# A change to a kernel

A Trainium2 kernel in raw Bass. Each change is traced through the code before it is run; then its result is given, and at the end why.

## The inputs

From the reference program:

~~~python
kernel_name = 'mk_perceiver_d1_seqx_r2_f409d2'
~~~

The reference program's inputs, by name, type and shape:

~~~text
x: float32 [32, 32, 1024]
ctx_2048: float32 [32, 257, 1024]
mask_BxS2_bk0: bool [32, 257]
L0_attn_Wq: float32 [1024, 1024]
L0_attn_Wk: float32 [1024, 1024]
L0_attn_Wv: float32 [1024, 1024]
L0_attn_Wo: float32 [1024, 1024]
L0_ffn_w_gate: float32 [4096, 1024]
L0_ffn_w_up: float32 [4096, 1024]
L0_ffn_w_down: float32 [1024, 4096]
~~~

## The kernel

This version passes the check below. Parts that the changes do not touch are left out, as marked.

~~~python
from contextlib import ExitStack
import concourse.bass as bass
from concourse import mybir
ALU = mybir.AluOpType
ACT = mybir.ActivationFunctionType
AX = mybir.AxisListType
F32 = mybir.dt.float32
F32R = mybir.dt.float32r
U8 = mybir.dt.uint8
P = 128
B, S, D, M = 32, 32, 1024, 257
MB = M // P * P
MT = MB // P
NT = B * S // P
BT = P // S
KD = D // P
HALF = 512
UNIT = 2048
H, DK = 16, 64
HG = 4
NG = H // HG
FT = HG * DK // P
# ... lines 23 to 28 left out
RING = 3
KP = KD // 2
SC, PT, RO = 4, 5, 6
# ... lines 32 to 43 left out
def build(nc, x_in, ctx_in, w_in, block_in, mask_in, ext_in, ext_t_in, turned_in, out):
    stack = ExitStack()
    with stack:
# ... lines 47 to 50 left out
        def sb_at(name, over, at, shape, dt=F32):
            return nc.alloc_sbuf_tensor_at(name, shape, dt, offset=offsets[over] + at)
# ... lines 53 to 57 left out
        causal = sb(stack, "causal", [P, S])
# ... lines 59 to 76 left out
        xt = sb(a, "xt", [P, KD, P])
        pT = sb(a, "pT", [P, MT, P])
        ext_row = [sb(a, f"ext_row{i}", [P, D]) for i in range(2)]
        extT = sb(a, "extT", [P, KD, B])
# ... lines 81 to 91 left out
        xT_hi = [None, sb(stack, "xT_hi1", [P, KD, HALF], F32R)]
        xT_lo = [None, sb(stack, "xT_lo1", [P, KD, HALF], F32R)]
        xT_hi[0] = sb(stack, "xT_hi0", [P, KD, HALF], F32R)
        xT_lo[0] = sb(stack, "xT_lo0", [P, KD, HALF], F32R)
# ... lines 96 to 100 left out
        qT = sb(s, "qT", [P, FT, NT * P])
        kT = sb(s, "kT", [P, FT, NT * P])
        v = sb(s, "v", [P, NT, HG * DK])
        att_pair = sb(s, "att_pair", [P, 2, 2, 2, S])
        att_p_pair = sb(s, "att_p_pair", [P, 2, HG, S])
        att_z_pair = sb(s, "att_z_pair", [P, 2, HG, P])
        att_neg_pair = sb(s, "att_neg_pair", [P, 2, HG])
        att_sum_pair = sb(s, "att_sum_pair", [P, 2, HG])
        att_inv_pair = sb(s, "att_inv_pair", [P, 2, HG])
        oT_hi_pair = [sb(s, f"oT_hi{i}", [P, 2, FT, P], F32R) for i in range(2)]
        oT_lo_pair = [sb(s, f"oT_lo{i}", [P, 2, FT, P], F32R) for i in range(2)]
        att = [att_pair[:, i] for i in range(2)]
        att_p = [att_p_pair[:, i] for i in range(2)]
        att_z = [att_z_pair[:, i] for i in range(2)]
# ... lines 115 to 117 left out
        oT_hi = [oT_hi_pair[t // 2 % 2][:, t % 2] for t in range(NT)]
        oT_lo = [oT_lo_pair[t // 2 % 2][:, t % 2] for t in range(NT)]
# ... lines 120 to 134 left out
        b_hi = [sb_at(f"b_hi{i}", o, at, [P, BLK], F32R) for i, (o, at) in enumerate(block_at)]
        b_lo = [sb_at(f"b_lo{i}", o, at + 2 * KB, [P, BLK], F32R) for i, (o, at) in enumerate(block_at)]
        raw_at = [("spare", 0), ("spare", 2 * KB), ("spare", 4 * KB), ("xn0", 2 * KB), ("w_lo2", 0), ("w_lo2", 2 * KB)]
        blk = [sb_at(f"blk{i}", o, at, [P, BLK]) for i, (o, at) in enumerate(raw_at)]
# ... lines 139 to 144 left out
        ps = stack.enter_context(nc.psum_tensor("ps", [P, 8, HALF], F32))
# ... lines 146 to 190 left out
        v_done = sem("v_done")
        q_kept = sem("q_kept")
        k_kept = sem("k_kept")
        v_kept = sem("v_kept")
        att_done = sem("att_done")
        att_read = sem("att_read")
        att_top_ready = sem("att_top_ready")
        att_exp = sem("att_exp")
        att_turned = sem("att_turned")
        z_zero = sem("z_zero")
        pv_done = sem("pv_done")
        oT_hi_done = sem("oT_hi_done")
        oT_ready = sem("oT_ready")
# ... lines 204 to 219 left out
        block_hi = sem("block_hi")
        block_lo = sem("block_lo")
        product_done = sem("product_done")
        part_kept = sem("part_kept")
        up_added = sem("up_added")
        c_done = sem("c_done")
        gate_silu = sem("gate_silu")
        hid_summed = sem("hid_summed")
        hid_diff = sem("hid_diff")
        hid_hi = sem("hid_hi")
        hid_lo = sem("hid_lo")
        hid_lo_late = sem("hid_lo_late")
        pair_done = sem("pair_done")
        third_done = sem("third_done")
        def sg(half):
            return xn[0][:, half * HALF:(half + 1) * HALF]
        def gf(half):
            return xn[1][:, half * HALF:(half + 1) * HALF]
        block = stack.enter_context(nc.Block())
        def by_act(c):
            return 2 if c % KP == 2 else 3
        def by_pe(c):
            return (c // KP, c % KP) not in LOADED
        def turned_before(c):
            return sum(by_pe(i) for i in range(c))
        def act_before(c):
            return sum(by_act(i) for i in range(c) if by_pe(i))
        def dve_before(c):
            return turned_before(c) * BT - act_before(c)
        ROW_BANKS = (6, 6, 0, 2, 6, 2, 6, 2)
        LAST_READOUT = 0
        def next_bank(t):
            return RO if t < NT - 1 else 2
        def row_buffer(t):
            return xn[0 if t and t % 2 == 0 else 1]
# ... lines 255 to 266 stand in the diff
        PARTS = ((0, 0), (1, 1), (1, 0), (0, 1))
        Y = 4
        X = 0
        DOWN_BANKS = (X, Y, X, Y, X, Y, X)
        DOWN_STARTS = (True, True, False, True, False, False, False)
        ADD_TO = ((0, 0), (0, 0), (0, 1), (1, 1), (1, 1), (0, 1), (1, 0))
        ADDED_TWICE = {1: 0, 4: 3, 5: 2}
        def part_of_x(place, q):
            half, col = ADD_TO[place]
            return x[:, half * 4 + 2 * q:half * 4 + 2 * q + 2, col * HALF:(col + 1) * HALF]
        def added(c, place, q):
            return c * ADDS + (FIRST_ADDED - ADDS + 2 * place + q + 1 + (place == 6 and q == 1))
        def w_slot(n):
            return (n if n < 14 else 14 + 2 * (n - 14)) % BLOCK_SLOTS
        def h_slot(k):
            return (15 + 2 * k) % BLOCK_SLOTS
        def raw_of(unit, i):
            return (4 * unit + i) % RAW_SLOTS
        def raw_count(c, unit, i):
            return ((c - 1) * 2 + (1 + (4 * unit + i) // RAW_SLOTS)) * 16
        def hidden(tensor, part):
            i, j = part
            return tensor[:, i, j * HALF:(j + 1) * HALF]
        FIRST_HIDDEN = (0, 2, 1, 3)
        def token_tile(halves, t):
            return halves[t // 4][:, :, t % 4 * P:(t % 4 + 1) * P]
        @block.sync
        def _(sync):
            def context(t, h, b):
                return sync.dma_start(ctx[t % RING][:, b, h, :, :], ctx_in[(t * 2 + h) * BT + b])
            def tile(t):
                sync.dma_start(x[:, t, :], x_in[:, t, :]).then_inc(x_full[t % 4], 16)
                for h in range(2):
                    for b in range(BT):
                        context(t, h, b).then_inc(ctx_full[t % RING][h], 16)
            def loaded(t):
# ... lines 303 to 386 left out
            for place in (1, 4, 5, 6):
                half, col = ADD_TO[place]
                cols = slice(col * HALF, (col + 1) * HALF)
# ... lines 390 to 395 left out
        def _(pool):
# ... lines 397 to 402 left out
            for b in range(BT):
                q = slice(b * S, (b + 1) * S)
                pool.wait_ge(const_done, 4 + b)
                pool.affine_select(out=causal[q, :], in_=causal[q, :], compare_op=ALU.is_ge,
                                   fill=CAUSAL_FILL, base=0, pattern=[[-1, S]],
# ... lines 408 to 423 left out
            def weights(slot, pair, wslot):
                pool.wait_ge(hi_done, pair + 1)
                pool.tensor_tensor(w_lo[wslot][:, :], raw[slot][:, :], w_hi[wslot][:, :].bitcast(F32),
                                   ALU.subtract).then_inc(split_done[slot], 1)
# ... lines 428 to 437 left out
            def first_queries(parts):
                pool.wait_ge(hi_done, 1)
                for part in parts:
                    cols = slice(part * HALF, (part + 1) * HALF)
                    ins = pool.tensor_tensor(w_lo[0][:, cols], raw[0][:, cols],
                                             w_hi[0][:, cols].bitcast(F32), ALU.subtract)
                    if part == 3:
                        ins.then_inc(split_done[0], 1)
            def add_extra(t):
                pool.wait_ge(ext_weighted, t + 1)
                for half in range(2):
                    cols = slice(half * HALF, (half + 1) * HALF)
# ... lines 450 to 483 left out
            def first_gate(parts):
                for part in parts:
                    cols = slice(part * HALF, (part + 1) * HALF)
                    ins = pool.tensor_tensor(w_lo[0][:, cols], raw[0][:, cols],
                                             w_hi[0][:, cols].bitcast(F32), ALU.subtract)
# ... lines 489 to 501 left out
            def block_split(c, n, src):
                pool.wait_ge(block_hi, (c - 1) * WB + (n + 1))
                slot = w_slot(n)
                pool.tensor_tensor(b_lo[slot][:, :], src[:, :], b_hi[slot][:, :].bitcast(F32),
                                   ALU.subtract).then_inc(block_lo, 1)
            def hidden_split(c, k, src):
                pool.wait_ge(hid_hi, (c - 1) * HB + (k + 1))
                pool.tensor_tensor(b_lo[h_slot(k)][:, :], src, b_hi[h_slot(k)][:, :].bitcast(F32),
                                   ALU.subtract).then_inc(hid_lo_late, 1)
# ... lines 511 to 514 left out
            def unit(c, u):
# ... lines 516 to 524 left out
                combine(s_sum, s_sum, a11, ALU.subtract)
                combine(a21, a11, a21, ALU.subtract)
# ... lines 527 to 529 left out
                combine(s_sum, a12, s_sum, ALU.subtract)
# ... lines 531 to 533 left out
            def down_unit(c):
# ... lines 535 to 539 left out
                combine(s_sum, b12, b11, ALU.subtract)
                block_split(c, 15, b21)
                pool.wait_ge(sum_done, (c - 1) * 12 + 9)
                combine(t_sum, b22, s_sum, ALU.subtract)
                combine(b12, b22, b12, ALU.subtract)
                block_split(c, 16, t_sum)
                split_before(c, 17)
                combine(t_sum, b21, t_sum, ALU.subtract)
# ... lines 548 to 559 left out
            def hidden_sum(dst, one, other):
                pool.tensor_tensor(dst, one, other, ALU.subtract).then_inc(hid_diff, 1)
# ... lines 562 to 569 left out
        def _(act):
            act.dma_start(extT[:, :, :], ext_t_in).then_inc(ext_t_full, 16)
            def next_turned(t):
                act.wait_ge(next_psum, t + 1)
                act.activation(flat(xt[:, 0:4, :]), ps[:, next_bank(t), :], ACT.Copy).then_inc(next_act_done, 1)
            def first_context(b):
                for j in range(2):
                    act.wait_ge(c_psum, 2 * b + j + 1)
                    act.activation(cT[j][:, b, :, 0:MB],
                                   ps[:, FIRST_BANKS[j][b], :].rearrange("p (e m) -> p e m", e=2), ACT.Copy)\
                        .then_inc(c_act_done, 1)
            def context(t, j, batches=range(BT)):
# ... lines 582 to 584 left out
                for b in batches:
# ... lines 586 to 588 left out
                    act.activation(cT[c % RING][:, b, :, 0:MB], ps[:, b, :].rearrange("p (e m) -> p e m", e=2), ACT.Copy)\
# ... lines 590 to 594 left out
            def probabilities(t):
                act.wait_ge(pt_psum, t + 1)
                act.activation(flat(pT[:, :, :]), ps[:, PT, 0:MB], ACT.Copy).then_inc(pt_ready, 1)
            def weigh_extra(t):
# ... lines 599 to 601 left out
                act.activation(row[:, :], row[:, :], ACT.Copy, scale=prob_ext[:, 0:1]).then_inc(ext_weighted, 1)
# ... lines 603 to 612 left out
            def row_hi(t):
                act.wait_ge(xt_psum, t + 1)
                act.activation(token_tile(xT_hi, t), tile_psum(ps, ROW_BANKS[t]), ACT.Copy)\
                    .then_inc(xt_hi_done, 1)
            def weights(slot, use, wslot):
                act.wait_ge(raw_full[slot], (use + 1) * 16)
                act.activation(w_hi[wslot][:, :], raw[slot][:, :], ACT.Copy).then_inc(hi_done, 1)
# ... lines 620 to 672 left out
                    act.wait_ge(xt_psum, NT + t - 1)
                act.activation(xn[t % 2][:, :], x[:, t, :], ACT.Identity, bias=shift[:, t, :],
                               scale=rstd[:, t, :]).then_inc(xn_ready, 1)
            def turned_hi(n, t):
                act.wait_ge(xt_psum, NT + t + 1)
                act.activation(token_tile(xT_hi, t), tile_psum(ps, TURN_BANKS[t]), ACT.Copy)\
                    .then_inc(xt_hi_done, 1)
            def keep_queries(g, j):
                act.wait_ge(q_done, g * 4 + (j + 1))
                act.activation(qT[:, j % 2, (j // 2) * HALF:(j // 2 + 1) * HALF],
                               ps[:, Q_BANKS[j], :], ACT.Copy, scale=DK ** -0.5).then_inc(q_kept, 1)
            def group(g, last=False):
                def exps(st):
                    act.wait_ge(att_top_ready, g * 8 + (st + 1))
                    rowsof = flat3(att[st % 2])
                    for h in range(HG):
                        ins = act.activation(att_p[st % 2][:, h, :], rowsof[:, h * S:(h + 1) * S], ACT.Exp,
                                             bias=att_neg[st % 2][:, h:h + 1],
                                             accum_out=att_sum[st % 2][:, h:h + 1])
                    ins.then_inc(att_exp, 1)
                def keep_values(t):
                    act.wait_ge(v_done, g * 8 + (t + 1))
                    act.activation(v[:, t, :], ps[:, 5, tile_cols(t)], ACT.Copy).then_inc(v_kept, 1)
                def exps_pair(i):
                    act.wait_ge(att_top_ready, g * 8 + 2 * (i + 1))
                    for t in range(2):
                        rowsof = flat3(att[t])
                        for h in range(HG):
                            ins = act.activation(att_p[t][:, h, :], rowsof[:, h * S:(h + 1) * S], ACT.Exp,
                                                 bias=att_neg[t][:, h:h + 1],
                                                 accum_out=att_sum[t][:, h:h + 1])
                    ins.then_inc(att_exp, 2)
                def keep_values_pair(i):
                    act.wait_ge(v_done, g * 8 + 2 * (i + 1))
                    act.activation(flat(v[:, 2 * i:2 * i + 2, :]), ps[:, VALUE_BANKS[i], :], ACT.Copy)\
# ... lines 708 to 715 stand in the diff
                act.wait_ge(k_done, g * 4 + 4)
                pair_split(g, 3)
                if not last:
                    keep_values_pair(0)
                    exps_pair(0)
                    keep_values_pair(1)
                    keep_values_pair(2)
                    keep_heads_pair(0)
                    exps_pair(1)
                    keep_values_pair(3)
                    pair_split(g, 4)
                    keep_heads_pair(1)
                    exps_pair(2)
                    keep_heads_pair(2)
                    exps_pair(3)
                    keep_queries(g + 1, 0)
                    keep_heads_pair(3)
                    keep_queries(g + 1, 1)
                    act.wait_ge(wo_done, (g + 1) * (NT * 2))
                    pair_split(g, 5)
                    return
                keep_values(0)
                def keep_heads(t):
                    act.wait_ge(pv_done, g * 8 + (t + 1))
                    act.activation(flat(oT_hi[t]), ps[:, 4, tile_cols(t)], ACT.Copy)\
                        .then_inc(oT_hi_done, 1)
                for st in range(NT + 1):
                    if last and st >= 4:
                        turned_hi(2, st - 4)
                    if last and st == NT - 1:
                        keep_heads(st - 1)
                        normalise(2, st - 3)
                    if 2 <= st < NT and not (last and st == NT - 1):
                        keep_heads(WITH_SCORES[st])
                    if st < NT:
# ... lines 751 to 776 left out
            def first_hidden(n):
# ... lines 778 to 782 left out
                act.activation(h_hi[:, k, half * HALF:(half + 1) * HALF], gf(half), ACT.Copy)\
                    .then_inc(h_hi_done, 1)
            def turned_sum_hi(n, dst, src):
                act.wait_ge(t_raw, n)
                act.activation(dst, src, ACT.Copy).then_inc(t_hi_done, 1)
            def block_high(c, n):
# ... lines 789 to 797 left out
                act.activation(b_hi[w_slot(n)][:, :], src[:, :], ACT.Copy).then_inc(block_hi, 1)
# ... lines 799 to 802 left out
            def hidden_high(c, k):
# ... lines 804 to 811 left out
                act.activation(b_hi[h_slot(k)][:, :], src, ACT.Copy).then_inc(hid_hi, 1)
            def keep(c, u, i):
# ... lines 814 to 816 left out
                act.activation(kept[i][:, :], ps[:, Y, :], ACT.Copy).then_inc(part_kept, 1)
# ... lines 818 to 892 left out
        def _(pe):
# ... lines 894 to 897 left out
            def turn(src, banks):
                for k in range(KD):
                    mm = pe.transpose(ps[:, banks + k // 4, (k % 4) * P:(k % 4 + 1) * P],
                                      src[:, k * P:(k + 1) * P], ident[:, :])
                return mm
# ... lines 903 to 912 left out
            def first_context():
                for b in range(BT):
                    pe.wait_ge(first_full[0][b], 16)
                    for j in range(2):
                        for e in range(2):
                            at = (2 * j + e) * P
                            for m in range(MT):
                                mm = pe.transpose(ps[:, FIRST_BANKS[j][b], e * MB + m * P:e * MB + (m + 1) * P],
                                                  ctx[0][:, b, 0, m, at:at + P], ident[:, :])
                        mm.then_inc(c_psum, 1)
                    for i in range(FILLERS[b]):
                        pe.transpose(ps[:, SC, 0:P], ident[:, :], ident[:, :])
            def context(t, j, batches=range(BT)):
# ... lines 926 to 931 left out
                for b in batches:
                    if t == 0 and j % 2 == 0:
                        pe.wait_ge(first_full[j // 2][b], 16)
                    if before is not None:
# ... lines 936 to 943 left out
                    for e in range(2):
                        at = (2 * j + e) % 4 * P
                        for m in range(MT):
                            mm = pe.transpose(ps[:, b, e * MB + m * P:e * MB + (m + 1) * P],
                                              ctx[t % RING][:, b, j // 2, m, at:at + P], ident[:, :])
                    mm.then_inc(c_psum, 1)
            def scores_of(t, j):
# ... lines 951 to 962 left out
                for e in range(2):
                    k = 2 * j + e
                    for b in range(BT):
                        q = slice(b * S, (b + 1) * S)
                        mm = pe.matmul(ps[q, SC, 0:M], xt[:, k, q], cT[c % RING][:, b, e, 0:M],
                                       start=(k == 0), stop=(k == KD - 1))
                mm.then_inc(scores_done, 1)
            def probabilities(t):
                pe.wait_ge(exp_done, t + 1)
                for m in range(MT):
                    mm = pe.transpose(ps[:, PT, m * P:(m + 1) * P], prob[:, m * P:(m + 1) * P], ident[:, :])
                mm.then_inc(pt_psum, 1)
            def readout(t):
# ... lines 976 to 984 left out
                bank = RO if t < NT - 1 else LAST_READOUT
                for h in range(2):
                    for m in range(MT):
                        for b in range(BT):
                            q = slice(b * S, (b + 1) * S)
                            mm = pe.matmul(ps[q, bank + h, :], pT[:, m, q], ctx[t % RING][:, b, h, m, :],
                                           start=(m == 0), stop=(m == MT - 1), skip_group_check=True)
                mm.then_inc(readout_done, 1)
# ... lines 993 to 1020 left out
                    probabilities(t)
                    context(t + 1, 2)
                else:
                    context(1, 1, range(0, 2))
                    probabilities(0)
                    context(1, 1, range(2, 4))
                readout(t)
                if t == 0:
                    context(1, 2)
                scores_of(t + 1, 0)
                scores_of(t + 1, 1)
                context(t + 1, 3)
                if t == 5:
                    turn_rows(0)
                if t == 6:
                    turn_rows(1)
                scores_of(t + 1, 2)
                if t == 6:
                    turn_rows(2)
                scores_of(t + 1, 3)
            turn_rows(3)
            turn_rows(4)
            probabilities(NT - 1)
            readout(NT - 1)
            turn_rows(5)
            def norm_tile(n, t):
                pe.wait_ge(xn_ready, NT + t + 1)
                if TURN_AFTER[t] is not None:
                    pe.wait_ge(xt_ready, NT + TURN_AFTER[t] + 1)
                turn(xn[t % 2], TURN_BANKS[t]).then_inc(xt_psum, 1)
            def stationary(slot, unit, k):
                at = (unit * KD + k) * P
                return w_hi[slot][:, at:at + P], w_lo[slot][:, at:at + P]
            def tokens(k, at, n):
                half, at = at // HALF, at % HALF
                return xT_hi[half][:, k, at:at + n], xT_lo[half][:, k, at:at + n]
# ... lines 1057 to 1063 stand in the diff
                        mm = pe.matmul(ps[q, h % 2, at:at + S], qT[r, h // 2, own], kT[r, h // 2, own],
                                       start=True, stop=True)
                return mm
            def job(bank, pair, j, slices=range(KD), at=0, n=HALF):
                for k in slices:
                    mm = three(ps[:, bank, at:at + n], stationary(pair % 2, j % 2, k),
                               tokens(k, (j // 2) * HALF + at, n), start=(k == 0), stop=(k == KD - 1))
                return mm
            def group(g, last=False):
                for j in (2, 3):
                    job(Q_BANKS[j], 0, j).then_inc(q_done, 1)
                pe.wait_ge(split_done[1], g + 1)
                for j in range(2 * FT):
                    if j < 2:
                        pe.wait_ge(wo_free, g * 16 + (j + 1))
# ... lines 1079 to 1090 stand in the diff
                    return mm
                def attend(t):
                    for h in range(HG):
                        r = slice((h % 2) * DK, (h % 2 + 1) * DK)
                        at = t % 2 * FT * P + h // 2 * P
# ... lines 1096 to 1104 stand in the diff
                                       start=(f == 0), stop=(f == FT - 1))
                    mm.then_inc(wo_done, 2)
                if not last:
                    def values_pair(i):
                        if i == 0:
                            pe.wait_ge(q_kept, g * 4 + 4)
# ... lines 1111 to 1127 stand in the diff
                        if t == 0:
                            pe.wait_ge(att_read, g * 8 + 4)
                        elif t == 3:
                            pe.wait_ge(att_read, g * 8 + 6)
                        pe.wait_ge(oT_ready, g * 8 + 2 * (t // 2 + 1))
                        if t == 1:
# ... lines 1134 to 1140 stand in the diff
                    values_pair(2)
                    scores_pair(1)
                    attend_pair(0)
                    values_pair(3)
                    project_tile(0)
                    scores_pair(2)
                    attend_pair(1)
                    project_tile(1)
                    project_tile(2)
                    project_tile(3)
                    scores_pair(3)
                    attend_pair(2)
                    pe.wait_ge(split_done[0], g + 2)
                    pe.wait_ge(v_kept, (g + 1) * 8)
                    job(Q_BANKS[0], 0, 0).then_inc(q_done, 1)
                    project_tile(4)
                    project_tile(5)
                    attend_pair(3)
                    pe.wait_ge(att_read, (g + 1) * 8)
                    job(Q_BANKS[1], 0, 1).then_inc(q_done, 1)
                    project_tile(6)
                    project_tile(7)
                    return
                def values_one(t):
                    if t == 0:
                        pe.wait_ge(q_kept, g * 4 + 4)
                    else:
                        pe.wait_ge(v_kept, g * 8 + t)
                    values(t, 5).then_inc(v_done, 1)
                def scores_one(st):
                    if st:
                        pe.wait_ge(att_read, g * 8 + st)
                    else:
                        pe.wait_ge(k_kept, g * 4 + 4)
                    scores(g, st).then_inc(att_done, 1)
                def attend_one(t):
                    pe.wait_ge(att_turned, g * 8 + (t + 1))
                    if t == NT - 1:
                        pe.wait_ge(v_kept, g * 8 + (t + 1))
                    if t >= 1:
                        pe.wait_ge(oT_ready, g * 8 + t)
                    attend(t).then_inc(pv_done, 1)
                def project_one(t):
                    if t == 0:
                        pe.wait_ge(split_done[3], g + 1)
                    pe.wait_ge(oT_ready, g * 8 + (t + 1))
                    pe.wait_ge(wo_free, g * 16 + (2 * t + 2))
                    project(t, 6)
# ... lines 1189 to 1203 left out
                pe.wait_ge(att_read, (g + 1) * 8)
# ... lines 1205 to 1209 left out
                job(0, 0, 0, range(4, KD))
# ... lines 1211 to 1220 left out
            job(Q_BANKS[0], 0, 0).then_inc(q_done, 1)
# ... lines 1222 to 1224 left out
            job(Q_BANKS[1], 0, 1).then_inc(q_done, 1)
# ... lines 1226 to 1229 left out
            job(1, 0, 1, range(3, KD)).then_inc(gu_done, 1)
            def gate_up(c, k, half, first=False):
# ... lines 1232 to 1234 left out
                for u in range(2):
                    mm = job(2 * n + u, k, 2 * half + u)
                mm.then_inc(gu_done, 1)
            def down(c):
                pe.wait_ge(split_done[2], c + (ATT_USES + 1))
                for i in range(2 * NT):
# ... lines 1241 to 1249 left out
                    for k in range(2):
                        at = k * D + half * HALF
                        mm = three(ps[:, i % 8, :],
                                   (h_hi[:, k, t * P:(t + 1) * P], h_lo[:, k, t * P:(t + 1) * P]),
                                   (w_hi[2][:, at:at + HALF], w_lo[2][:, at:at + HALF]),
                                   start=(k == 0), stop=(k == 1))
                    mm.then_inc(down_done, 1)
# ... lines 1257 to 1269 left out
            def token_side(place, s):
                hi, lo, first = TOKENS[place]
                if first is None:
                    return hi[:, s * HALF:(s + 1) * HALF], lo[:, s * HALF:(s + 1) * HALF]
                return hi[:, first + s, :], lo[:, first + s, :]
            def unit(c, u):
                for place in range(7):
                    n = 7 * u + place
                    slot, bank = w_slot(n), Y + UNIT_BANKS[place]
# ... lines 1279 to 1298 left out
                    for s in range(4):
# ... lines 1300 to 1302 left out
                        for m, (a, b) in enumerate(((0, 0), (0, 1), (1, 0))):
                            mm = pe.matmul(ps[:, bank, :], stat[a], moving[b], start=first and m == 0,
                                           stop=(s == 3 and m == 2), skip_group_check=True)
                    mm.then_inc(product_done, 1)
            def down_unit(c):
                for place in range(7):
# ... lines 1309 to 1316 left out
                    for i in range(4):
# ... lines 1318 to 1321 left out
                        for m, (a, b) in enumerate(((0, 0), (0, 1), (1, 0))):
                            mm = pe.matmul(ps[:, DOWN_BANKS[place] + i, :], stat[a], moving[b],
                                           start=DOWN_STARTS[place] and m == 0, stop=m == 2,
                                           skip_group_check=True)
                        if i % 2:
                            mm.then_inc(pair_done, 1)
                        elif place == 6 and i == 2:
                            mm.then_inc(third_done, 1)
# ... lines 1330 to 1334 left out
        def _(dve):
# ... lines 1336 to 1353 left out
            def next_normalise(t):
# ... lines 1355 to 1357 left out
                dve.tensor_scalar(xn[0][:, :], x[:, t, :], mean_var_next[:, 0:1], rstd_next[:, :],
                                  ALU.subtract, ALU.mult).then_inc(next_ready, 1)
# ... lines 1360 to 1400 left out
            def add_readout(t):
# ... lines 1402 to 1404 left out
                bank = RO if t < NT - 1 else LAST_READOUT
                for half in range(2):
                    part = x[:, t, half * HALF:(half + 1) * HALF]
                    ins = dve.scalar_tensor_tensor(out=part, in0=ps[:, bank + half, :],
# ... lines 1409 to 1419 left out
            def row_lo(t):
                dve.wait_ge(xt_hi_done, t + 1)
                dve.tensor_tensor(token_tile(xT_lo, t), tile_psum(ps, ROW_BANKS[t]),
                                  token_tile(xT_hi, t).bitcast(F32), ALU.subtract).then_inc(xt_ready, 1)
# ... lines 1424 to 1459 left out
            row_lo(3)
            add_readout(NT - 1)
            row_lo(4)
            row_stats(NT - 1)
            row_lo(5)
            row_lo(6)
            row_lo(7)
            own = [0, 0]
            class at:
                base = 0
            def mark(ins):
                own[0] += 1
                ins.then_inc(dve_own, 1)
            def settle():
                dve.wait_ge(dve_own, at.base + own[0])
            def tile_stats(t):
                mark(both_stats(stats, t))
                settle()
                mark(dve.bn_aggr(mean_var[:, t, :], stats[:, :, :]))
                settle()
                dve.tensor_scalar(mean_var[:, t, 1:2], mean_var[:, t, 1:2], EPS, None, ALU.add)\
                    .then_inc(var_ready, 1)
            def turned_lo(n, t):
                dve.wait_ge(xt_hi_done, NT + t + 1)
                dve.tensor_tensor(token_tile(xT_lo, t), tile_psum(ps, TURN_BANKS[t]),
                                  token_tile(xT_hi, t).bitcast(F32), ALU.subtract).then_inc(xt_ready, 1)
            dve.memset(att_inv[0][:, :], 0.0).then_inc(wo_free, 2)
            def add_projected(g, t, bank=6):
                dve.wait_ge(wo_done, g * 16 + 2 * (t + 1))
                part = x[:, t, :].rearrange("p (e n) -> p e n", e=2)
                dve.tensor_tensor(part, ps[:, bank:bank + 2, :], part, ALU.add).then_inc(wo_free, 2)
            def group(g, last=False):
                for j in range(2 * FT):
                    dve.wait_ge(k_done, g * 4 + (j + 1))
                    dve.tensor_copy(kT[:, j % 2, (j // 2) * HALF:(j // 2 + 1) * HALF], ps[:, K_BANKS[j], :])\
# ... lines 1495 to 1501 stand in the diff
                                             ALU.add)
                def mask_scores(st):
                    two = st % 2
                    dve.wait_ge(att_done, g * 8 + (st + 1))
                    masked(st).then_inc(att_read, 1)
                    dve.wait_ge(att_read, g * 8 + (st + 1))
                    dve.tensor_reduce(att_neg[two][:, :],
                                      flat3(att[two]).rearrange("p (h k) -> p h k", h=HG), AX.X,
                                      ALU.max, negate=True).then_inc(att_top_ready, 1)
                def turn_probabilities(st):
                    two = st % 2
                    dve.wait_ge(att_exp, g * 8 + (st + 1))
                    mark(dve.reciprocal(att_inv[two][:, :], att_sum[two][:, :]))
                    settle()
                    mark(dve.tensor_tensor(att_p[two][:, :, :], att_p[two][:, :, :],
                                           att_inv[two][:, :].unsqueeze(2).broadcast_to([P, HG, S]),
                                           ALU.mult))
                    settle()
                    for b in range(BT):
                        q = slice(b * S, (b + 1) * S)
                        ins = dve.transpose(att_z_pair[q, two, :, b * S:(b + 1) * S], att_p_pair[q, two, :, :])
                    ins.then_inc(att_turned, 1)
                def heads_lo(t):
                    dve.wait_ge(oT_hi_done, g * 8 + (t + 1))
                    dve.tensor_tensor(flat(oT_lo[t]), ps[:, 4, tile_cols(t)], flat(oT_hi[t]).bitcast(F32),
# ... lines 1527 to 1532 stand in the diff
                    dve.tensor_reduce(att_neg_pair[:, :, :].rearrange("p t h -> p (t h)"),
                                      att_pair[:, :, :, :, :].rearrange("p t a b k -> p (t a b) k"), AX.X,
                                      ALU.max, negate=True).then_inc(att_top_ready, 2)
                def turn_pair(i):
                    inverse = att_inv_pair[:, :, :].rearrange("p t h -> p (t h)")
                    probs = att_p_pair[:, :, :, :].rearrange("p t h k -> p (t h) k")
                    zeros = att_z_pair[:, :, :, :].rearrange("p t h k -> p (t h) k")
                    dve.wait_ge(att_exp, g * 8 + 2 * (i + 1))
                    mark(dve.reciprocal(inverse, att_sum_pair[:, :, :].rearrange("p t h -> p (t h)")))
                    settle()
                    mark(dve.tensor_tensor(probs, probs, inverse.unsqueeze(2).broadcast_to([P, 2 * HG, S]),
                                           ALU.mult))
                    settle()
                    for b in range(BT):
                        q = slice(b * S, (b + 1) * S)
                        ins = dve.transpose(zeros[q, :, b * S:(b + 1) * S], probs[q, :, :])
# ... lines 1549 to 1557 stand in the diff
                    for i in range(4):
                        if i == 2:
                            add_tile(0)
                        mask_tile(2 * i)
                        if i:
                            heads_lo_pair(i - 1)
                        mask_tile(2 * i + 1)
                        tops_pair(i)
                        if i == 2:
                            add_tile(1)
                        if i == 3:
                            add_tile(3)
                        turn_pair(i)
                        if i == 2:
                            add_tile(2)
                    add_tile(4)
                    add_tile(5)
                    heads_lo_pair(3)
                    add_tile(6)
                    add_tile(7)
                    return
                for st in range(NT + 2):
                    if st == NT - 1:
                        turned_lo(2, st - 4)
                    if 2 <= st <= 3:
                        heads_lo(WITH_SCORES[st])
                    if st < NT:
                        mask_scores(st)
                    if 3 < st < NT:
                        heads_lo(WITH_SCORES[st])
                    if st >= 4 and st != NT - 1:
                        turned_lo(2, st - 4)
                    if st == NT - 1:
                        add_projected(g, st - 2)
                    if st < NT:
                        turn_probabilities(st)
                    if st == 3:
                        heads_lo(2)
                    if st == NT:
                        heads_lo(NT - 1)
                    if st >= 2:
                        if st != NT - 1:
                            add_projected(g, st - 2)
                        if st == NT + 1:
                            dve.wait_ge(hi_done, ATT_PAIRS + 2)
                            dve.tensor_tensor(w_lo[1][:, :], raw[1][:, :], w_hi[1][:, :].bitcast(F32),
                                              ALU.subtract).then_inc(split_done[1], 1)
# ... lines 1605 to 1609 left out
            base = at.base
            with dve.Fori(0, NG - 1) as g:
                at.base = g * GROUP_MARKS + base
                group(g)
                assert own[0] - start == GROUP_MARKS, own[0] - start
            at.base = base + GROUP_MARKS * (NG - 2)
# ... lines 1616 to 1618 left out
            def first_hidden(n):
                k, half = n // 2, n % 2
                cols = slice(half * HALF, (half + 1) * HALF)
# ... lines 1622 to 1625 left out
            def first_hidden_lo(n):
                k, half = n // 2, n % 2
                cols = slice(half * HALF, (half + 1) * HALF)
                dve.wait_ge(h_hi_done, FIRST_HIDDEN.index(n) + 1)
                dve.tensor_tensor(h_lo[:, k, cols], gf(half), h_hi[:, k, cols].bitcast(F32),
                                  ALU.subtract).then_inc(h_ready, 1)
# ... lines 1632 to 1638 left out
            inputs = (slice(0, 4), slice(4, 8))
# ... lines 1640 to 1654 left out
            def turned_sum_lo(n, dst, src, high):
                dve.wait_ge(t_hi_done, n)
                dve.tensor_tensor(dst, src, high.bitcast(F32), ALU.subtract).then_inc(t_ready, 1)
            first_hidden(0)
            dve.wait_ge(split_done[0], ATT_USES + 1)
            combine(raw[0][:, :], b22[0], b12[0], ALU.subtract)
            first_hidden_lo(0)
            first_hidden(2)
            combine(raw[1][:, :], b22[1], b12[1], ALU.subtract)
# ... lines 1664 to 1667 left out
            combine(t1_raw[:, :], b12[0], b11[0], ALU.subtract)
# ... lines 1669 to 1677 left out
            combine(t1_raw[:, :], t1_raw[:, :], b11[1], ALU.subtract, raw=True)
# ... lines 1679 to 1681 left out
            combine(t4_raw[:, :], b21[0], t2_raw[:, :], ALU.subtract)
# ... lines 1683 to 1691 left out
            SUM_OF = ((1, 0, 1), (2, 2, 0), (3, 2, 3), (2, 1, 2))
            def gather(c, u, i):
                bank, k, to = SUM_OF[i]
# ... lines 1695 to 1698 left out
                if u == 0:
                    dve.tensor_tensor(hidden(hid, PARTS[i]), ps[:, Y + bank, :], kept[k][:, :], ALU.add)\
                        .then_inc(c_done, 1)
                else:
                    dve.tensor_tensor(ps[:, Y + to, :], ps[:, Y + bank, :], kept[k][:, :], ALU.add)\
# ... lines 1704 to 1710 left out
            def low(c, k):
                src = (A11, A12, h_sum[1][:, :], h_sum[0][:, :])[k]
                dve.wait_ge(hid_hi, (c - 1) * HB + (k + 1))
                dve.tensor_tensor(b_lo[h_slot(k)][:, :], src, b_hi[h_slot(k)][:, :].bitcast(F32),
                                  ALU.subtract).then_inc(hid_lo, 1)
            def add(c, place, q):
# ... lines 1717 to 1731 left out
                bank = DOWN_BANKS[place] + 2 * q
                part = part_of_x(place, q)
                dve.tensor_tensor(part, ps[:, bank:bank + 2, :], part, ALU.add).then_inc(down_added, 1)
            A11, A12, A21, A22 = [hidden(hid, part) for part in ((0, 0), (1, 0), (0, 1), (1, 1))]
            with dve.Fori(1, NC) as c:
# ... lines 1737 to 1747 left out
                combine_hidden(h_sum[1][:, :], h_sum[0][:, :], A11, ALU.subtract)
# ... lines 1749 to 1764 left out
def tile_psum(ps, bank):
    return ps[:, bank:bank + 2, :].rearrange("p e (k n) -> p (e k) n", n=P)
def kernel(x, ctx_2048, mask_BxS2_bk0, L0_attn_Wq, L0_attn_Wk, L0_attn_Wv, L0_attn_Wo,
# ... lines 1768 to 1777 left out
    def tiles_of(w, first, n):
        part = np.asarray(w)[first * P:(first + n) * P]
        return part.reshape(n, P, KD, P).transpose(3, 0, 2, 1).reshape(P, -1)
    def moving(w, first, n):
        part = np.asarray(w)[first * P:(first + n) * P]
        return part.reshape(n * P, KD, P).transpose(2, 1, 0).reshape(P, -1)
# ... lines 1784 to 1787 left out
    for g in range(NG):
        pairs += [tiles_of(L0_attn_Wq, g * FT, FT), tiles_of(L0_attn_Wk, g * FT, FT),
                  moving(L0_attn_Wv, g * FT, FT), by_input(L0_attn_Wo, g * FT, FT)]
# ... lines 1791 to 1802 left out
    by_token = np.broadcast_to(msk[:, None, :], (B, S, M))
    arrays = {
# ... lines 1805 to 1809 left out
        "ext": np.ascontiguousarray(np.broadcast_to(ctx[:, MB][:, None, :], (B, S, D)).reshape(NT, P, D)),
        "ext_t": np.ascontiguousarray(ctx[:, MB].T.reshape(KD, P, B).transpose(1, 0, 2)),
# ... lines 1812 to 1816 left out
    out = nc.dram_tensor("out", (B * S, D), F32, kind="ExternalOutput").ap()
    build(nc, *args, out)
    r = run_bass_kernel_spmd(nc, [{f"in_{n}": arr for n, arr in arrays.items()}], core_ids=[0])
    return r.results[0]["out"].reshape(B, S, D)
~~~

## The check

Each version is built for the chip and then run in the instruction-level simulator with its race detector on. The run must end, and the outputs must be finite and agree with the reference within bounds. A version can fail by a data race, a semaphore race, a deadlock, NaN or inf, wrong values, a read of memory that it has not written, or a refusal by the build. The simulator fills memory that was never written with NaN and refuses most reads of bytes that still belong to an earlier tile.

## Change 1, to the kernel above

~~~diff
--- before.py
+++ after.py
@@ -255,12 +255,16 @@
         TURN_BANKS = (2, 2, 2, 2, 2, 2, 2, 6)
         TURN_AFTER = (None, 0, 1, 2, 3, 4, 5, None)
         FIRST_BANKS = ((0, 1, 2, 3), (7, 6, 5, 4))
-        Q_BANKS = (5, 1, 4, 0)
+        Q_BANKS = (5, 4, 1, 0)
         K_BANKS = (2, 3, 6, 7)
         def tile_cols(t):
             return slice(t % 2 * FT * P, (t % 2 + 1) * FT * P)
+        PAIR_HEADS = slice(4 * S, 4 * S + 2 * FT * 2 * S)
         VALUE_BANKS = (5, 2, 5, 5)
         PROJECT_BANKS = (6, 2)
+        def pair_heads(pair):
+            return pair[:, :, :, :].rearrange("p t f (u q) -> p u (t f) q", u=2)
+        pair_heads_psum = ps[:, 0:2, PAIR_HEADS].rearrange("p u (a q) -> p u a q", q=2 * S)
         WITH_SCORES = (None, None, 0, 1, 3, 4, 5, 6)
         UNIT_BANKS = (0, 2, 0, 1, 0, 3, 2)
         UNIT_STARTS = (True, True, False, True, False, True, False)
@@ -708,8 +712,7 @@
                         .then_inc(v_kept, 2)
                 def keep_heads_pair(i):
                     act.wait_ge(pv_done, g * 8 + 2 * (i + 1))
-                    act.activation(oT_hi_pair[i % 2][:, :, :, :].rearrange("p a b c -> p (a b c)"), ps[:, 4, :],
-                                   ACT.Copy).then_inc(oT_hi_done, 2)
+                    act.activation(pair_heads(oT_hi_pair[i % 2]), pair_heads_psum, ACT.Copy).then_inc(oT_hi_done, 2)
                 keep_queries(g, 2)
                 keep_queries(g, 3)
                 pair_split(g, 2)
@@ -1057,7 +1060,7 @@
             def scores(g, st):
                 for h in range(HG):
                     r = slice((h % 2) * DK, (h % 2 + 1) * DK)
-                    at = st % 2 * FT * P + h // 2 * S
+                    at = st % 2 * 2 * S + h // 2 * S
                     for b in range(BT):
                         q = slice(b * S, (b + 1) * S)
                         own = slice(st * P + b * S, st * P + (b + 1) * S)
@@ -1079,12 +1082,15 @@
                     job(K_BANKS[j], 1, j).then_inc(k_done, 1)
                 pe.wait_ge(split_done[2], g + 1)
                 W = HG * DK
-                def values(t, bank, then=None):
+                def values(t, bank, then=None, heads=None):
                     for k in range(KD):
                         if k == KD - 1 and then == 0:
                             pe.wait_ge(k_kept, g * 4 + 4)
                         elif k == KD - 1 and then:
                             pe.wait_ge(att_read, g * 8 + then)
+                        if k == KD - 1 and heads is not None:
+                            pe.wait_ge(att_turned, g * 8 + 2 * (heads + 1))
+                            pe.wait_ge(v_kept, g * 8 + 2 * (heads + 1))
                         mm = three(ps[:, bank, tile_cols(t)], tokens(k, t * P, P),
                                    (w_hi[0][:, k * W:(k + 1) * W], w_lo[0][:, k * W:(k + 1) * W]),
                                    start=(k == 0), stop=(k == KD - 1))
@@ -1096,9 +1102,14 @@
                         mm = pe.matmul(ps[r, 4, at:at + P], v[:, t, h * DK:(h + 1) * DK],
                                        att_z[t % 2][:, (h % 2) * 2 + h // 2, :], start=True, stop=True)
                     return mm
-                def project(t, bank):
+                def turned_and_kept(i):
+                    pe.wait_ge(att_turned, g * 8 + 2 * (i + 1))
+                    pe.wait_ge(v_kept, g * 8 + 2 * (i + 1))
+                def project(t, bank, heads=None):
                     for f in range(FT):
                         for half in range(2):
+                            if heads is not None and f == FT - 1 and half == 1:
+                                turned_and_kept(heads)
                             at = f * D + half * HALF
                             mm = three(ps[:, bank + half, :], (oT_hi[t][:, f, :], oT_lo[t][:, f, :]),
                                        (w_hi[1][:, at:at + HALF], w_lo[1][:, at:at + HALF]),
@@ -1111,17 +1122,24 @@
                         elif i > 1:
                             pe.wait_ge(v_kept, g * 8 + 4 * (i - 1) - 2)
                         values(2 * i, VALUE_BANKS[i])
-                        values(2 * i + 1, VALUE_BANKS[i], (0, None, 2, None)[i]).then_inc(v_done, 2)
+                        values(2 * i + 1, VALUE_BANKS[i], (0, None, 2, None)[i],
+                               0 if i == 2 else None).then_inc(v_done, 2)
                     def scores_pair(i):
                         scores(g, 2 * i)
                         scores(g, 2 * i + 1).then_inc(att_done, 2)
+                    def attend_pairwise(t):
+                        for h in range(HG):
+                            r = slice((h % 2) * DK, (h % 2 + 1) * DK)
+                            at = PAIR_HEADS.start + (t % 2 * FT + h // 2) * 2 * S
+                            for u in range(2):
+                                two = slice(u * 2 * S, (u + 1) * 2 * S)
+                                mm = pe.matmul(ps[r, u, at:at + 2 * S], v[two, t, h * DK:(h + 1) * DK],
+                                               att_z[t % 2][two, (h % 2) * 2 + h // 2, two],
+                                               start=True, stop=True)
+                        return mm
                     def attend_pair(i):
-                        pe.wait_ge(att_turned, g * 8 + 2 * (i + 1))
-                        pe.wait_ge(v_kept, g * 8 + 2 * (i + 1))
-                        if i:
-                            pe.wait_ge(oT_ready, g * 8 + 2 * i)
-                        attend(2 * i)
-                        attend(2 * i + 1).then_inc(pv_done, 2)
+                        attend_pairwise(2 * i)
+                        attend_pairwise(2 * i + 1).then_inc(pv_done, 2)
                     def project_tile(t):
                         if t == 0:
                             pe.wait_ge(split_done[3], g + 1)
@@ -1134,7 +1152,7 @@
                             pe.wait_ge(v_kept, g * 8 + 4)
                         elif t > 1:
                             pe.wait_ge(wo_free, g * 16 + 2 * t)
-                        project(t, PROJECT_BANKS[t % 2])
+                        project(t, PROJECT_BANKS[t % 2], {0: 1, 3: 2, 5: 3}.get(t))
                     values_pair(0)
                     scores_pair(0)
                     values_pair(1)
@@ -1495,7 +1513,7 @@
                         .then_inc(k_kept, 1)
                 def masked(st):
                     two = st % 2
-                    at = two * FT * P
+                    at = two * 2 * S
                     src = ps[:, 0:2, at:at + 2 * S].rearrange("p e (h k) -> p e h k", h=2)
                     return dve.tensor_tensor(att_pair[:, two, :, :, :], src,
                                              causal[:, :].unsqueeze(1).unsqueeze(1).broadcast_to([P, 2, 2, S]),
@@ -1527,6 +1545,8 @@
                                       ALU.subtract).then_inc(oT_ready, 1)
                 def mask_tile(st):
                     dve.wait_ge(att_done, g * 8 + 2 * (st // 2 + 1))
+                    if st >= 2:
+                        dve.wait_ge(pv_done, g * 8 + 2 * (st // 2))
                     masked(st).then_inc(att_read, 1)
                 def tops_pair(i):
                     dve.wait_ge(att_read, g * 8 + 2 * (i + 1))
@@ -1549,9 +1569,8 @@
                     ins.then_inc(att_turned, 2)
                 def heads_lo_pair(i):
                     dve.wait_ge(oT_hi_done, g * 8 + 2 * (i + 1))
-                    dve.tensor_tensor(oT_lo_pair[i % 2][:, :, :, :].rearrange("p a b c -> p (a b c)"), ps[:, 4, :],
-                                      oT_hi_pair[i % 2][:, :, :, :].rearrange("p a b c -> p (a b c)").bitcast(F32),
-                                      ALU.subtract).then_inc(oT_ready, 2)
+                    dve.tensor_tensor(pair_heads(oT_lo_pair[i % 2]), pair_heads_psum,
+                                      pair_heads(oT_hi_pair[i % 2]).bitcast(F32), ALU.subtract).then_inc(oT_ready, 2)
                 def add_tile(t):
                     add_projected(g, t, PROJECT_BANKS[t % 2])
                 if not last:
~~~

### Trace

1. The diff in order.
 - `Q_BANKS` becomes (5, 4, 1, 0): j=1 and j=2 exchange banks 1 and 4.
 - New `PAIR_HEADS`, `pair_heads`, `pair_heads_psum`: head outputs of a pair in banks 0 and 1.
 - `keep_heads_pair` (ACT) reads that view.
 - `scores` and `masked` use a column step of 2*S instead of FT*P.
 - `values` and `project` gain a `heads` argument with waits on `att_turned` and `v_kept`.
 - `attend_pairwise` replaces `attend` for pairs; `attend_pair` loses three waits.
 - `project_tile` passes heads for t = 0, 3, 5.
 - `mask_tile` adds a `pv_done` wait.
 - `heads_lo_pair` (DVE) reads the new view.

2. Geometry. FT = 4*64//128 = 2, S = 32. `PAIR_HEADS` is 128 to 384. Scores use `st % 2 * 64 + h // 2 * 32`, so columns 0 to 127 of banks 0 and 1. Heads use 128 + (t%2*2 + h//2)*64, reaching 128, 192, 256 and 320, each 64 wide, ending at 384. The two regions are disjoint and remain inside 512 columns. `masked` takes 0:64 for even st and 64:128 for odd st, matching the writer in both paths.

3. Do values land under the right index? The PSUM view is [P, 2, 4, 64] with a = t*2 + f. `pair_heads` turns [P, 2, 2, 128] into u, (t f), q; strides 256 and 128 merge, giving [P, 2, 4, 64]. Head h lands on partitions (h%2)*64 and f = h//2, as in `attend`. Token u*64+q lands in bank u, column q of its block. Indices agree.

4. Is a 64-row contraction sufficient? `attend` contracted all 128 rows against block-diagonal `att_z`; `turn_pair` writes only `zeros[q, :, b*S:(b+1)*S]`. For u=0, output tokens 0..63 depend on keys 0..63 (b=0,1); for u=1 on 64..127 (b=2,3). The dropped products are with zeros. Operands are [64, 64] and [64, 64], both beginning at partition 64u; output starts at 0 or 64. That is legal tiling.

5. Do different row tiles write one bank? The Trainium skill, page PSUM, says two row tiles in one bank × quadrant collide. Here row tile u writes bank u. `scores` uses row tile h%2 and bank h%2, so neighbours in one bank share the row tile. Each matmul has start and stop both true, so a cleared written-bit destroys no partial sum.

6. Operand forms. The ACT and DVE views have three free dims, unit step inside. DVE has one PSUM input and one SBUF input, both from partition 0. Writes go to SBUF. Nothing here is illegal.

7. Bank exchange. At a group's end, job j=0 writes bank 5 after `v_kept (g+1)*8`, and j=1 writes bank 4. Bank 4's last reader in this group was `keep_queries(g, 1)`, and `values_pair(0)` waited for `q_kept g*4+4`. The next group's j=2 writes bank 1 and j=3 bank 0: `project_tile(6)` waited for `oT_ready g*8+8`, after ACT and DVE both read the heads; `att_read (g+1)*8` was waited as well. For the first group, bank 4 was SC, whose exp preceded `probabilities(NT-1)`. Bank 1 was the last readout; the waits before the first jobs are partly left out, and the old order already wrote bank 1 one job earlier. In the last group, `attend` writes bank 4 after `values_one(0)` waited for all four queries. Closed.

8. Are the removed waits replaced? With g=0:
 - attend 0: the last slice of values(5) waits `att_turned` 2 and `v_kept` 2.
 - attend 1: project(0) waits both at 4, and oT_ready 2 at its entry.
 - attend 2: project(3) waits both at 6, with oT_ready 4.
 - attend 3: project(5) waits both at 8, with oT_ready 6.
 Every one precedes its `attend_pair` on PE, so `v`, `att_z` and the reused head banks are covered.

9. Can PE write banks 0/1 under a reader? scores_pair(1) follows att_read 2. attend 0 follows scores 1; DVE mask 2 now waits `pv_done` 2, so it begins after attend 0. scores_pair(2) follows att_read 4, hence mask 3, and on the DVE queue heads_lo 0 before it. attend 1 is ahead of mask 4 by `pv_done` 4. scores_pair(3) follows att_read 6. attend 2 is ahead of mask 6 by `pv_done` 6. attend 3 follows att_turned 8, so masks 6 and 7 are finished. PE writes are ordered with both readers.

10. Can ACT and DVE read banks 0/1 together? `keep_heads_pair(0)` waits `pv_done` 2, as does mask_tile(2), which reads columns 0:64 of the same banks. Nothing orders those two reads. The PSUM page says the chip counts read against read as a collision. This is a real exposure. Bytes do not overlap and neither access writes; a detector of unordered conflicting accesses pairs at least one write. heads_lo 0 waits for ACT, so only the masks overlap. Whether the check counts two reads is not settled by the printed lines.

11. Deadlock? project(0) waits att_turned 4: turn 1 needs mask 2 (att_done 4, pv_done 2), heads_lo 0 (ACT keep heads 0), mask 3 and exps 1. All the PE work involved precedes project(0), and add_tile(0) comes after turn 1. project(3) waits att_turned 6: turn 2 follows add_tile(1), needing only project(1). add_tile(2) is after turn 2 and needs project(2), complete. mask 6 needs scores 3 and attend 2, both issued before project(4). project(5) waits att_turned 8: turn 3 follows add_tile(3), available. ACT has exps 3, then keep_queries(g+1, 0), whose job precedes project(4). keep_heads 3 then gets attend 3, before PE's final projections. No cycle.

12. Semaphores. `pv_done` gains a second waiter; its increments come only from PE in order, and a pair reaches 2*(i+1) only at its end. The Fori factor g*8 matches four increments of 2. No mark count changes.

13. Weighing. Numbers, waits and index maps agree. The riskiest new access is DVE's mask read beside ACT's heads read in banks 0/1; `pv_done` closes it against PE writes, leaving only read against read. The forecast is a pass, with a PSUM bank conflict between those reads as the main alternative.

Verdict before the run: it passes the check (chance of passing: 69 in 100).

### Result

The version failed with a data race.

~~~text
PsumBankConflict: PSUM bank conflict (core 0): Activation READ(ps) and the earlier DVE READ(ps) both use PSUM bank 0, partitions 0-31, and nothing orders them: the earlier instruction is DVE instruction #220 and engine Activation is only synchronized with DVE instructions through #219.
Prior Instruction I-5752 : DVE TensorTensor wait:S[pv_done]>=R[DVE_tmp_5729] out=[dt.float32@att_pair_set:[[256, 128], [1, 128]]] in=[dt.float32@ps_set:[[4096, 128], [512, 2], [1, 64]], dt.float32@causal_set:[[32, 128], [0, 2], [0, 2], [1, 32]]] op=AluOpType.add  update:S[att_read]++1
Current Instruction I-1180 : ACT Activation out=[dt.float32r@oT_hi0_set:[[512, 128], [64, 2], [128, 4], [1, 64]]] in=[dt.float32@ps_set+128:[[4096, 128], [512, 2], [1, 256]], 0, 1, 0] func=ActivationFunctionType.Copy  update:S[oT_hi_done]+=2
~~~

## Trying a fix

Step 10 found this fault: DVE #220, `masked` behind its `pv_done` wait, and `keep_heads_pair`'s Activation both read bank 0 of `ps`, unordered. `mask_tile` must wait for ACT's `oT_hi_done` instead, which also covers `pv_done` and every later pair.

~~~diff
--- before.py
+++ after.py
@@ -1547,5 +1547,5 @@
                     dve.wait_ge(att_done, g * 8 + 2 * (st // 2 + 1))
                     if st >= 2:
-                        dve.wait_ge(pv_done, g * 8 + 2 * (st // 2))
+                        dve.wait_ge(oT_hi_done, g * 8 + 2 * (st // 2))
                     masked(st).then_inc(att_read, 1)
                 def tops_pair(i):
~~~

The mask of tile 2*i now starts after ACT has copied heads pair i-1, so the two bank reads are ordered. The copy itself follows the previous masks through `att_turned` and `pv_done`. ACT issues each head copy before the next exps, and `heads_lo_pair` already waited for the same count, so no cycle appears. What remains is a second conflict in left-out waits around the exchanged query banks, which seems less likely than a pass. Chance of passing: 85 in 100.

The patched version passed the check.

The run confirms that waiting for `oT_hi_done` ends the conflict, and no second one showed at the exchanged query banks; the patched version was not run on a chip. The patch cures the fault. It gives up the even mask's chance to run before or beside ACT's head copy. For odd tiles the wait adds nothing, as `heads_lo_pair(i - 1)` already waits for that count. The "must" in the try is too strong: by the printed lines, `keep_heads_pair(i)` for i below 3 could instead wait for the `att_read` count of mask 2*i + 2, which orders the same two reads the other way round. That was not tried.

## Why change 1 failed

The deciding rule is on the Trainium skill's page PSUM: a ScalarE read and a VectorE read of one bank × quadrant at the same time collide, even at disjoint columns, and colliding readers mostly get wrong data. Before the change the heads stood in bank 4 and the scores in banks 0 and 1, so the two readers shared no bank. One `pv_done` count releasing both engines cannot order them with each other.

The trace in hindsight. Step 10 wrote "Nothing orders those two reads" and cited the skill's rule, then set the rule aside with "a detector of unordered conflicting accesses pairs at least one write". Nothing printed supports that assumption. The page counts reads against reads, so the finding should have decided the forecast.

The same step's "only the masks overlap" can be narrowed. Within each pair after the first only the even mask is exposed, since `mask_tile(2 * i + 1)` follows `heads_lo_pair(i - 1)`, which waits for `oT_hi_done`.

Step 13 rightly said that `pv_done` closes the access against PE writes and leaves read against read, but it still forecast a pass. The patched version keeps the PE order too, because ACT waits for `pv_done` before the copy that raises `oT_hi_done`. Steps 3, 4, 8 and 11 hold against the printed code.

To carry over. When a change moves data into a PSUM bank that another engine reads, check every pair of accesses by two different engines to that bank and quadrant, a ScalarE read and a VectorE read at disjoint columns included. Two engines released by the same semaphore value are not ordered with each other by that wait.
